# A change to a kernel

A Trainium2 kernel in raw Bass. Each change is traced through the code before it is run; then its result is given, and at the end why.

## The inputs

From the reference program:

~~~python
kernel_name = 'mk_prb_d2_jaxref_r8_d96c57'
~~~

The reference program's inputs, by name, type and shape:

~~~text
L0_attn_x: float32 [4, 1024, 128]
L0_attn_W_qkv: float32 [128, 384]
L0_attn_W_o: float32 [128, 128]
L0_ffn_wqkv: float32 [2, 128, 1536]
L0_ffn_q_scale: float32 [2, 64]
L0_ffn_k_scale: float32 [2, 64]
L0_ffn_wo: float32 [2, 512, 128]
L0_ffn_ln_g: float32 [2, 128]
L0_ffn_ln_b: float32 [2, 128]
L0_ffn_w1: float32 [2, 128, 682]
L0_ffn_b1: float32 [2, 682]
L0_ffn_w2: float32 [2, 341, 128]
L0_ffn_b2: float32 [2, 128]
L1_attn_Wq: float32 [128, 128]
L1_attn_Wk: float32 [128, 128]
L1_attn_Wv: float32 [128, 128]
L1_attn_Wo: float32 [128, 128]
L1_ffn_gate_w: float32 [8, 128]
L1_ffn_gate_b: float32 [8]
L1_ffn_w1: float32 [8, 128, 512]
L1_ffn_b1: float32 [8, 512]
L1_ffn_w2: float32 [8, 512, 128]
L1_ffn_b2: float32 [8, 128]
~~~

## The kernel

This version passes the check below. Parts that the changes do not touch are left out, as marked.

~~~python
import math
from contextlib import ExitStack
import numpy as np
import concourse.bass as bass
from concourse import mybir
F32 = mybir.dt.float32
BF16 = mybir.dt.bfloat16
U32 = mybir.dt.uint32
ALU = mybir.AluOpType
ACT = mybir.ActivationFunctionType
AX = mybir.AxisListType
B, T, D = 4, 1024, 128
NT = T // 128
H, DH = 16, 8
HG, GH = 4, 4
SLOT = 32
# ... lines 17 to 23 left out
M_ROW = 64
Q_PART = [0, 0, 1, 1, 0, 2]
K_PART = [0, 1, 0, 1, 2, 0]
def constant_arrays():
# ... lines 28 to 47 left out
    t = np.arange(T, dtype=np.float32)
# ... lines 49 to 51 left out
    power = ((t - T // 2) / np.float32(WIN // 2)).astype(np.float32)
# ... lines 53 to 55 left out
    tabs = np.stack([np.cos(fr) * sc * 8.0, np.sin(fr) * sc * sign * 8.0,
# ... lines 57 to 59 left out
def build(nc, a, c, out):
    ctx = ExitStack()
    with ctx:
        taken = {}
        def sb(name, shape, dt=F32, where=ctx):
            taken[name] = taken.get(name, 0) + 1
            return where.enter_context(nc.sbuf_tensor(name if taken[name] == 1 else f"{name}_{taken[name]}", shape, dt))
        sems = {}
        def S(name):
            if name not in sems:
                sems[name] = ctx.enter_context(nc.semaphore(name))
# ... lines 71 to 77 stand in the diff
        w_out1 = sb("w_out1", [128, D])
        w_qkv = sb("w_qkv", [128, DEPTH, 3 * INNER])
        w_o = sb("w_o", [128, DEPTH, 4, D])
        w_up = sb("w_up", [128, DEPTH, 2 * HID])
# ... lines 82 to 89 left out
        ident = sb("ident", [128, 128])
        identb = sb("identb", [128, 128], BF16)
        causalb = sb("causalb", [128, 2, 128], BF16)
        keep = sb("keep", [128, 128])
        windowb = sb("windowb", [128, 2, 4, 128], BF16)
        head_of = sb("head_of", [128, H])
        rope = sb("rope", [128, 2, T])
# ... lines 97 to 102 stand in the diff
        hT = sb("hT", [128, T])
        def chain(eng, sem):
            n = [0]
            def link(ins):
                n[0] += 1
                ins.then_inc(sem, 1)
                eng.wait_ge(sem, n[0])
            return link
        def end_phase():
            nc.all_engine_barrier()
            nums = sorted(s.num for s in sems.values())
            assert nums[-1] - nums[0] == len(nums) - 1
            nc.gpsimd.sem_clear(range(nums[0], nums[-1] + 1))
            nc.all_engine_barrier()
        with ExitStack() as tmp:
# ... lines 118 to 121 left out
            loads = [
                (w_attn0[:], a["w_attn0"]), (w_out0[:], a["w_out0"]), (w_attn1[:], a["w_attn1"]), (w_out1[:], a["w_out1"]),
# ... lines 124 to 128 left out
                (ident[:], c["ident"]), (causalf[:], c["causal"]), (keep[:], c["keep"]), (windowf[:], c["window"]),
                (head_of[:], c["head_of"]), (rope[:], c["rope"]), (xposf[:], c["xpos"]),
                (scales[:], a["scales"].partition_broadcast(128)),
            ]
            with nc.Block() as block:
                @block.sync
                def _(sp):
                    for dst, src in loads:
                        sp.dma_start(dst, src).then_inc(S("weights_in"), 16)
                    sp.wait_ge(S("weights_in"), 16 * len(loads))
                @block.gpsimd
                def _(pool):
                    pool.memset(tie[:], 1.0).then_inc(S("tie"), 1)
                    pool.wait_ge(S("tie"), 1)
                    pool.affine_select(out=tie[:], in_=tie[:], compare_op=ALU.is_gt, fill=0.0,
# ... lines 144 to 149 stand in the diff
                    dve.tensor_copy(identb[:], ident[:])
                    dve.tensor_copy(causalb[:], causalf[:])
                    for r in range(4):
                        dve.tensor_copy(windowb[:, :, r, :], windowf[:])
                    for l in range(DEPTH):
                        for k in range(4):
                            dve.tensor_tensor(xpos[:, l, k], xposf[:, k], scales[:, l, k].unsqueeze(1).to_broadcast([128, NT, LD]), ALU.mult)
        end_phase()
        def layer_norm(block, x, dst, ready, tag, before_pow=None):
            @block.vector
            def _(dve):
                link = chain(dve, S(tag + "_dve"))
# ... lines 162 to 168 left out
                dve.tensor_scalar(var_eps[:], mean_var[:, :, 1], 1e-5, None, ALU.add).then_inc(S(tag + "_var"), 1)
                dve.wait_ge(S(tag + "_rstd"), 1)
                for i in range(NT):
                    dve.tensor_scalar(dst[:, i, :], x[:, i, :], mean_var[:, i, 0:1], rstd[:, i:i + 1],
                                      ALU.subtract, ALU.mult).then_inc(S(tag + "_normed"), 1)
            @block.gpsimd
            def _(pool):
                if before_pow:
                    before_pow(pool)
                pool.wait_ge(S(tag + "_var"), 1)
                pool.tensor_tensor(rstd[:], var_eps[:], minus_half[:, 0:NT], ALU.pow).then_inc(S(tag + "_rstd"), 1)
# ... lines 180 to 183 left out
        def shifted_evac(eng, copy, bank, half, sem):
            t0 = 512 * half
            copy(hT[0:64, t0:t0 + 512], PS[0:64, bank, :])
            n = 512 if half == 0 else 511
# ... lines 188 to 286 stand in the diff
            with nc.Block() as block:
                @block.sync
                def _(sp):
                    sp.dma_start(x_tok[:], x_dram[b]).then_inc(S("x_in"), 16)
                layer_norm(block, x_tok, xs_tok, lambda dve: dve.wait_ge(S("x_in"), 16), "ln0")
                @block.tensor
                def _(pe):
                    for i in range(NT):
                        pe.wait_ge(S("ln0_normed"), i + 1)
                        last = pe.transpose(PS[:, i // 4, 128 * (i % 4):128 * (i % 4) + 128], xs_tok[:, i, :], ident[:])
                        if i % 4 == 3:
                            last.then_inc(S("xT_bank"), 1)
                @block.scalar
                def _(act):
                    for j in range(2):
                        act.wait_ge(S("xT_bank"), j + 1)
                        act.activation(xT[:, 512 * j:512 * j + 512], PS[:, j, :], ACT.Copy)
            end_phase()
            with ExitStack() as tmp:
                Vst = sb("Vst", [128, NT, H, SLOT], F32, tmp)
# ... lines 307 to 362 stand in the diff
                            last = pe.matmul(PS[:, m % 3, 0:hi - lo], Qs[:, g % 3, h, 128 * i:128 * i + 128], Ks[:, g % 3, h, lo:hi],
                                             start=True, stop=not diag)
                            if diag:
# ... lines 366 to 377 stand in the diff
                            if diag:
# ... lines 379 to 506 stand in the diff
                    NV = 4
                    raw = sb("raw", [128, 2, 3, INNER], F32, tmp)
                    sq = sb("sq", [128, 2, INNER], F32, tmp)
                    ra = sb("ra", [128, 2, INNER], F32, tmp)
# ... lines 511 to 515 left out
                    kT = sb("kT", [128, 4, WIN + T], F32, tmp)
# ... lines 517 to 524 left out
                    with nc.Block() as block:
# ... lines 526 to 529 left out
                        def _(pe):
                            for i in range(NT):
                                pe.transpose(PS[:, i // 4, 128 * (i % 4):128 * (i % 4) + 128], xs_tok[:, i, :], ident[:]).then_inc(S("h_turned"), 1)
                            def project_qk(i):
# ... lines 534 to 540 left out
                                last.then_inc(S("qk_made"), 1)
                            def project_v(i):
# ... lines 543 to 546 left out
                                pe.matmul(PS[:, 2, :], hT[:, 128 * i:128 * i + 128], w_qkv[:, l, 2 * INNER:3 * INNER], start=True, stop=True).then_inc(S("v_made"), 1)
# ... lines 548 to 591 left out
                            def values(g, i):
# ... lines 593 to 634 left out
                        def _(act):
# ... lines 636 to 638 left out
                            def raw_qk(i):
                                act.wait_ge(S("qk_made"), i + 1)
                                if i >= 2:
                                    act.wait_ge(S("rot"), 2 * (i - 1))
                                act.activation(raw[:, i % 2, 0:2].rearrange("p n d -> p (n d)"), PS[:, 0:2, :].rearrange("p n d -> p (n d)"), ACT.Copy).then_inc(S("raw_qk"), 1)
# ... lines 644 to 647 left out
                            def raw_v(i):
                                act.wait_ge(S("v_made"), i + 1)
# ... lines 650 to 652 left out
                                act.activation(raw[:, i % 2, 2], PS[:, 2, :], ACT.Copy).then_inc(S("raw_v"), 1)
                            def weights_out(g, i):
                                act.wait_ge(S(f"turned_p{g}"), i + 1)
                                act.activation(PT[:, 4 * g:4 * g + 4].rearrange("p k t -> p (k t)"), PS[:, 3 + g, :], ACT.Copy).then_inc(S(f"p_features{g}"), 1)
                            def q_out(i):
                                act.wait_ge(S("turned_qk0"), i + 1)
                                act.activation(qT[:, i % 2].rearrange("p k t -> p (k t)"), PS[:, 3, :], ACT.Copy).then_inc(S("qk_features0"), 1)
                            def k_out(i):
                                act.wait_ge(S("turned_qk1"), i + 1)
                                act.activation(kT[:, :, WIN + 128 * i:WIN + 128 * i + 128], PS[:, 4, :].rearrange("p (k t) -> p k t", k=4), ACT.Copy).then_inc(S("qk_features1"), 1)
# ... lines 663 to 667 left out
                            for s in range(NT + 2):
# ... lines 669 to 672 left out
                                if s >= 2:
                                    act.wait_ge(S("o_turned"), s - 1)
                                    act.activation(oT[:].rearrange("p k t -> p (k t)"), PS[:, 3, :], ACT.Copy).then_inc(S("o_features"), 1)
# ... lines 676 to 681 left out
                                if s < NT:
                                    act.wait_ge(S("less_max"), s + 1)
                                    act.activation(sm[:, s % 2], sm[:, s % 2], ACT.Exp).then_inc(S("p"), 1)
# ... lines 685 to 687 left out
                        def _(dve):
# ... lines 689 to 695 left out
                            def rotate(i):
                                dve.wait_ge(S("sq"), i + 1)
                                dve.reduce_sum(ss[:], sq[:].rearrange("p n (h d) -> p n h d", h=LH), AX.X).then_inc(S("ss"), 1)
                                if i:
                                    dve.wait_ge(S("qk"), i)
                                for n in range(2):
# ... lines 702 to 705 left out
                                    dve.tensor_tensor(rb[:, n].rearrange("p (h a d) -> p h a d", h=LH, a=2), x[:, :, ::-1, :], sin, ALU.mult).then_inc(S("rot"), 1)
# ... lines 707 to 711 left out
                                dve.tensor_tensor(qk[:].rearrange("p n (h d) -> p (n h) d", h=LH), ra[:].rearrange("p n (h d) -> p (n h) d", h=LH),
                                                  nrm[:].rearrange("p n h -> p (n h)").unsqueeze(2).to_broadcast([128, 2 * LH, LD]), ALU.mult).then_inc(S("qk"), 1)
# ... lines 714 to 734 left out
                            for s in range(NT + 2):
# ... lines 736 to 741 left out
                                if s >= 2:
                                    dve.wait_ge(S("back"), s - 1)
                                    dve.tensor_tensor(xs_tok[:, s - 2, :], xs_tok[:, s - 2, :], PS[:, 7, 512 - D:512], ALU.add).then_inc(S("xs"), 1)
# ... lines 745 to 768 left out
                with ExitStack() as tmp:
# ... lines 770 to 773 left out
                    with nc.Block() as block:
                        @block.sync
                        def _(sp):
                            sp.dma_start(hs[1:128, :, 64:], xs_tok[0:127, :, 64:]).then_inc(S("shift"), 16)
                            sp.dma_start(hs[0:1, 1:, 64:], xs_tok[127:128, 0:NT - 1, 64:]).then_inc(S("shift"), 16)
# ... lines 779 to 814 left out
                        def _(act):
                            for n in range(6):
                                cw = HID_CHUNKS[n % 3][1]
                                act.wait_ge(S("up"), n + 1)
                                if n >= 2:
                                    act.wait_ge(S("hid"), n - 1)
                                act.activation(gl[0:cw, n % 2, :], PS[0:cw, 3 + 2 * (n % 2), :], ACT.Gelu, bias=b_up[0:cw, l, 1, n % 3:n % 3 + 1]).then_inc(S("gelu"), 1)
                        @block.vector
                        def _(dve):
                            for j in range(2):
                                dve.wait_ge(S("hn_turned"), j + 1)
                                dve.tensor_scalar(hn[:, 512 * j:512 * j + 512], PS[:, j, :], ln_gb[:, l, 0:1], ln_gb[:, l, 1:2], ALU.mult, ALU.add).then_inc(S("hn"), 1)
                            dve.tensor_tensor(xs_tok[:], xs_tok[:], b_down[:, l].unsqueeze(1).to_broadcast([128, NT, D]), ALU.add).then_inc(S("xb"), 1)
# ... lines 828 to 843 left out
                def _(pe):
                    for i in range(NT):
                        pe.wait_ge(S("ln1_normed"), i + 1)
                        last = pe.transpose(PS[:, i // 4, 128 * (i % 4):128 * (i % 4) + 128], xs_tok[:, i, :], ident[:])
                        if i % 4 == 3:
                            last.then_inc(S("xT_bank"), 1)
                @block.scalar
                def _(act):
                    for j in range(2):
                        act.wait_ge(S("xT_bank"), j + 1)
                        act.activation(xT[:, 512 * j:512 * j + 512], PS[:, j, :], ACT.Copy)
            end_phase()
            with ExitStack() as tmp:
# ... lines 857 to 867 left out
                Vst = sb("Vst1", [128, NT, H, SLOT], F32, tmp)
                r_q = sb("r_q", [128, T], F32, tmp)
                r_k = sb("r_k", [128, T], F32, tmp)
                QT = 256
                Qs = sb("Qs1", [128, 2, H, QT], BF16, tmp)
                Ks = sb("Ks1", [128, 2, H, QT], BF16, tmp)
                scr = sb("scr1", [128, 2, T], F32, tmp)
                parts = sb("parts1", [128, 2, 3, T], BF16, tmp)
                O = sb("O1", [128, HG, 128], F32, tmp)
                y_tok = sb("y_tok1", [128, 2, D], F32, tmp)
                den = sb("den1", [128, HG, GH], F32, tmp)
                yT = sb("yT1", [128, 128], F32, tmp)
# ... lines 880 to 886 left out
                ROTS = [(n, j) for j in range(2) for n in range(2)]
# ... lines 888 to 902 left out
                order = [(step, k) for _, step, k in sorted(places)]
# ... lines 904 to 907 left out
                with nc.Block() as block:
                    @block.tensor
                    def _(pe):
# ... lines 911 to 914 left out
                        def rotate(r):
                            n, j = ROTS[r]
                            if r >= 2:
                                pe.wait_ge(S("rotated"), r - 1)
                            for k in range(2):
                                last = pe.matmul(PS[:, 3 + 2 * (r % 2) + k, :], w_attn1[:, 2 * n + k, :], xT[:, 512 * j:512 * j + 512], start=True, stop=True)
                            last.then_inc(S("qk_made"), 1)
# ... lines 922 to 999 left out
                        def turn_out(i):
                            pe.wait_ge(S("O_copied"), i + 1)
                            if i:
                                pe.wait_ge(S("x_added"), x_adds["project_y", i - 1])
                            for g in range(HG):
                                last = pe.transpose(PS[:, 7, 128 * g:128 * g + 128], O[:, g, :], ident[:])
                            last.then_inc(S("O_turned"), 1)
                        def turn_y(i):
                            pe.wait_ge(S("y"), i + 1)
                            pe.transpose(PS[:, 7, 0:128], y_tok[:, i % 2, :], ident[:]).then_inc(S("y_turned"), 1)
                        def project_y(i):
                            pe.wait_ge(S("yT"), i + 1)
                            pe.matmul(PS[:, 7, 0:D], yT[:], w_out1[:], start=True, stop=True).then_inc(S("y_projected"), 1)
# ... lines 1013 to 1076 left out
                    def _(dve):
# ... lines 1078 to 1101 left out
                        def rotate(r):
# ... lines 1103 to 1107 left out
                            dve.tensor_tensor(q, turned[:, 0], turned[:, 1], ALU.add).then_inc(S("rotated"), 1)
                            dve.wait_ge(S("rotated"), r + 1)
                            dve.tensor_scalar(scr[:, n, 512 * j:512 * j + 512], q, 0.0, None, ALU.min).then_inc(S("phi_in"), 1)
                        def phi(r):
# ... lines 1112 to 1115 left out
                            dve.scalar_tensor_tensor(q, q, 0.0, s, ALU.max, ALU.add).then_inc(S("phi"), 1)
# ... lines 1117 to 1121 left out
                            dve.tensor_copy(p[2], s).then_inc(S("parts"), 1)
# ... lines 1123 to 1149 left out
                        def normalise(i):
# ... lines 1151 to 1188 left out
                    def _(pool):
                        pool.memset(Qs[:].bitcast(U32), 0).then_inc(S("zeroed"), 1)
                        pool.memset(Ks[:].bitcast(U32), 0).then_inc(S("zeroed"), 1)
                        pool.memset(Vst[:, :, :, DH:SLOT], 0.0).then_inc(S("zeroed"), 1)
                        pool.wait_ge(S("zeroed"), 3)
                        pool.memset(Vst[:, :, :, DH:DH + 1], 1.0).then_inc(S("zeroed"), 2)
                    @block.sync
                    def _(sp):
                        def parts_out(r):
# ... lines 1198 to 1273 left out
~~~

## The check

Each version is built for the chip and then run in the instruction-level simulator with its race detector on. The run must end, and the outputs must be finite and agree with the reference within bounds. A version can fail by a data race, a semaphore race, a deadlock, NaN or inf, wrong values, a read of memory that it has not written, or a refusal by the build. The simulator fills memory that was never written with NaN and refuses most reads of bytes that still belong to an earlier tile.

## Change 1, to the kernel above

~~~diff
--- before.py
+++ after.py
@@ -71,7 +71,7 @@
             return sems[name]
         PS = ctx.enter_context(nc.psum_tensor("PS", [128, 8, 512], F32))
         parts_dram = nc.dram_tensor("parts_dram", (2, 128, 3, T), BF16, kind="Internal").ap()
-        max_dram = nc.dram_tensor("max_dram", (HG, 3, GH * NT, 128), BF16, kind="Internal").ap()
+        max_dram = nc.dram_tensor("max_dram", (HG, 2, 3, GH * 4, 128), BF16, kind="Internal").ap()
         w_attn0 = sb("w_attn0", [128, 5, D])
         w_out0 = sb("w_out0", [128, D])
         w_attn1 = sb("w_attn1", [128, 5, D])
@@ -97,6 +97,7 @@
         xpos = sb("xpos", [128, DEPTH, 4, NT, LD])
         minus_half = sb("minus_half", [128, 2 * LH])
         tie = sb("tie", [128, E, E])
+        zero = sb("zero", [128, 1])
         x_tok = sb("x_tok", [128, NT, D])
         xs_tok = sb("xs_tok", [128, NT, D])
         xT = sb("xT", [128, T])
@@ -144,6 +145,7 @@
                                        base=0, pattern=[[1, E], [-1, E]], channel_multiplier=0).then_inc(S("tie"), 1)
                     pool.wait_ge(S("tie"), 2)
                     pool.memset(minus_half[:], -0.5)
+                    pool.memset(zero[:], 0.0)
                 @block.vector
                 def _(dve):
                     dve.wait_ge(S("weights_in"), 16 * len(loads))
@@ -188,99 +190,10 @@
             return copy(hT[64:128, t0 + 1:t0 + 1 + n], PS[64:128, bank, 0:n])
         def act_copy(act):
             return lambda o, i: act.activation(o, i, ACT.Copy)
-        def projections(block, w, xT, phi, Vst, r_q, r_k, scr, parts, Qs, Ks):
-            @block.tensor
-            def _(pe):
-                for n in range(4):
-                    for j in range(2):
-                        last = pe.matmul(PS[:, 2 * n + j, :], w[:, n, :], xT[:, 512 * j:512 * j + 512], start=True, stop=True)
-                    last.then_inc(S("proj"), 1)
-                pe.wait_ge(S("proj_read"), 1)
-                for i in range(NT):
-                    last = pe.matmul(PS[:, i // 4, 128 * (i % 4):128 * (i % 4) + 128], xT[:, 128 * i:128 * i + 128], w[:, 4, :], start=True, stop=True)
-                last.then_inc(S("proj_v"), 1)
-                if phi:
-                    pe.wait_ge(S("rotated"), 2)
-                    pe.wait_ge(S("v_out"), 1)
-                    for i in range(NT):
-                        last = pe.transpose(PS[:, i // 4, 128 * (i % 4):128 * (i % 4) + 128], r_k[:, 128 * i:128 * i + 128], ident[:])
-                    last.then_inc(S("k_turned"), 1)
-            @block.vector
-            def _(dve):
-                link = chain(dve, S("proj_dve"))
-                for n, r in enumerate((r_q, r_k)):
-                    dve.wait_ge(S("proj"), 2 * n + 1)
-                    dve.tensor_tensor(scr[:, 0], PS[:, 4 * n:4 * n + 2, :].rearrange("p a b -> p (a b)"), rope[:, 0], ALU.mult).then_inc(S("proj_read"), 1)
-                    dve.wait_ge(S("proj"), 2 * n + 2)
-                    dve.wait_ge(S("proj_read"), n + 1)
-                    link(dve.tensor_tensor(scr[:, 1], PS[:, 4 * n + 2:4 * n + 4, :].rearrange("p a b -> p (a b)"), rope[:, 1], ALU.mult))
-                    if phi:
-                        link(dve.tensor_tensor(r[:], scr[:, 0], scr[:, 1], ALU.add))
-                        dve.tensor_scalar(scr[:, 0], r[:], 0.0, None, ALU.min).then_inc(S("phi_in"), 1)
-                        dve.wait_ge(S("phi_out"), n + 1)
-                        dve.scalar_tensor_tensor(r[:], r[:], 0.0, scr[:, 1], ALU.max, ALU.add).then_inc(S("rotated"), 1)
-                    else:
-                        dve.tensor_tensor(r[:], scr[:, 0], scr[:, 1], ALU.add).then_inc(S("rotated"), 1)
-                    dve.wait_ge(S("rotated"), n + 1)
-                    link(dve.tensor_copy(parts[:, n, 0], r[:]))
-                    link(dve.tensor_tensor(scr[:, 0], r[:], parts[:, n, 0], ALU.subtract))
-                    link(dve.tensor_copy(parts[:, n, 1], scr[:, 0]))
-                    link(dve.tensor_tensor(scr[:, 1], scr[:, 0], parts[:, n, 1], ALU.subtract))
-                    dve.tensor_copy(parts[:, n, 2], scr[:, 1]).then_inc(S("parts"), 1)
-                    dve.wait_ge(S("parts"), n + 1)
-            @block.scalar
-            def _(act):
-                if phi:
-                    for n in range(2):
-                        act.wait_ge(S("phi_in"), n + 1)
-                        act.activation(scr[:, 1], scr[:, 0], ACT.Exp).then_inc(S("phi_out"), 1)
-                act.wait_ge(S("proj_v"), 1)
-                for j in range(2):
-                    last = act.activation(Vst[:, 4 * j:4 * j + 4, :, 0:DH],
-                                          PS[:, j, :].rearrange("p (i h d) -> p i h d", i=4, h=H), ACT.Copy)
-                last.then_inc(S("v_out"), 1)
-            @block.sync
-            def _(sp):
-                for n in range(2):
-                    sp.wait_ge(S("parts"), n + 1)
-                    sp.dma_start(parts_dram[n], parts[:, n]).then_inc(S("parts_out"), 16)
-                sp.wait_ge(S("parts_out"), 32)
-            @block.gpsimd
-            def _(pool):
-                pool.memset(Qs[:].bitcast(U32), 0)
-                pool.memset(Ks[:].bitcast(U32), 0).then_inc(S("zeroed"), 1)
-                pool.memset(Vst[:, :, :, DH:SLOT], 0.0).then_inc(S("zeroed"), 1)
-                pool.wait_ge(S("zeroed"), 2)
-                pool.memset(Vst[:, :, :, DH:DH + 1], 1.0).then_inc(S("zeroed"), 1)
-                if not phi:
-                    pool.wait_ge(S("zeroed"), 3)
-                    pool.memset(Ks[M_ROW:M_ROW + 3], 1.0)
         def restack(sp, dst, n, g, head0, heads, t0, tn, sem):
             part = (Q_PART, K_PART)[n][g]
             src = parts_dram[n].rearrange("(h d) j t -> d h j t", d=DH)[:, head0:head0 + heads, part, t0:t0 + tn]
             sp.dma_start(dst[DH * g:DH * g + DH], src).then_inc(sem, 16)
-        def out_projection(pe_wait, block, y_tok, yT, w, dst, tag):
-            @block.tensor
-            def _(pe):
-                pe_wait(pe)
-                for i in range(NT):
-                    last = pe.transpose(PS[:, i // 4, 128 * (i % 4):128 * (i % 4) + 128], y_tok[:, i, :], ident[:])
-                last.then_inc(S(tag + "_turned"), 1)
-                pe.wait_ge(S(tag + "_yT"), 2)
-                for i in range(NT):
-                    last = pe.matmul(PS[:, 2 + i // 4, 128 * (i % 4):128 * (i % 4) + 128], yT[:, 128 * i:128 * i + 128], w[:], start=True, stop=True)
-                last.then_inc(S(tag + "_out"), 1)
-            @block.scalar
-            def _(act):
-                act.wait_ge(S(tag + "_turned"), 1)
-                for j in range(2):
-                    act.activation(yT[:, 512 * j:512 * j + 512], PS[:, j, :], ACT.Copy).then_inc(S(tag + "_yT"), 1)
-            @block.vector
-            def _(dve):
-                dve.wait_ge(S(tag + "_out"), 1)
-                for j in range(2):
-                    dve.tensor_tensor(dst[:, 4 * j:4 * j + 4, :], x_tok[:, 4 * j:4 * j + 4, :],
-                                      PS[:, 2 + j, :].rearrange("p (i d) -> p i d", i=4), ALU.add)
         x_dram = a["x"].rearrange("b (i p) d -> b p i d", p=128)
         out_dram = out.rearrange("b (i p) d -> b p i d", p=128)
         with nc.Fori(0, B) as b:
@@ -307,56 +220,84 @@
                 y_tok = sb("y_tok", [128, NT, D], F32, tmp)
                 Qs = sb("Qs", [128, 3, GH, T], BF16, tmp)
                 Ks = sb("Ks", [128, 3, GH, T], BF16, tmp)
-                with ExitStack() as tmp2:
-                    scr = sb("scr", [128, 2, T], F32, tmp2)
-                    r_qk = sb("r_qk", [128, T], F32, tmp2)
-                    parts = sb("parts", [128, 2, 3, T], BF16, tmp2)
-                    with nc.Block() as block:
-                        projections(block, w_attn0, xT, False, Vst, r_qk, r_qk, scr, parts, Qs, Ks)
-                    end_phase()
+                parts = sb("parts", [128, 2, 3, T], BF16, tmp)
                 NP = 8
                 P = sb("P", [128, NP, 512], F32, tmp)
                 O = sb("O", [128, T], F32, tmp)
                 yT = sb("yT", [128, T], F32, tmp)
-                mx = sb("mx", [128, 2, GH, NT, 2], F32, tmp)
-                mT = sb("mT", [GH * NT, 128], F32, tmp)
-                mT2 = sb("mT2", [GH * NT, 128], F32, tmp)
-                m_parts = sb("m_parts", [GH * NT, 3, 128], BF16, tmp)
+                mx = sb("mx", [128, 2, GH, 4, 2], F32, tmp)
+                mT = sb("mT", [GH * 4, 128], F32, tmp)
+                mT2 = sb("mT2", [GH * 4, 128], F32, tmp)
+                m_parts = sb("m_parts", [GH * 4, 3, 128], BF16, tmp)
                 den = sb("den", [128, 4, GH], F32, tmp)
-                zero_rows = sb("zero_rows", [3, GH, T], BF16, tmp)
-                tiles = [(i, lo, min(lo + 512, 128 * (i + 1))) for i in range(NT) for lo in range(0, 128 * (i + 1), 512)]
-                units1 = [(h, *t) for h in range(GH) for t in tiles]
-                blocks2 = [(i, max(lo, 128 * i), lo + 512) for i in range(NT) for lo in (0, 512) if lo + 512 > 128 * i]
-                U1, U2 = len(units1), len(blocks2) * GH
-                assert U1 == U2
-                U = U1
-                N_UNITS = HG * U
-                LEAD = U + 16
-                order = []
-                for m in range(N_UNITS + LEAD + 12):
+                ROTS = [(n, j) for j in range(2) for n in range(2)]
+                STAGES = [(g, j) for g in range(HG) for j in range(2)]
+                units1 = [(G, h, i, lo, min(lo + 512, 128 * (i + 1)))
+                          for G, (g, j) in enumerate(STAGES) for i in range(4 * j, 4 * j + 4)
+                          for lo in range(0, 128 * (i + 1), 512) for h in range(GH)]
+                units2 = [(G, h, i, max(512 * j, 128 * i), 512 * (j + 1))
+                          for G, (g, j) in enumerate(STAGES) for i in range(4 * j + 4) for h in range(GH)]
+                N_UNITS = len(units1)
+                assert N_UNITS == len(units2)
+                end1 = [sum(u[0] <= G for u in units1) for G in range(len(STAGES))]
+                end2 = [sum(u[0] <= G for u in units2) for G in range(len(STAGES))]
+                LEAD = max(e - f for e, f in zip(end1, [0] + end2)) + 14
+                order = [("rotate", 0), ("v", 0), ("rotate", 1), ("v", 1), ("rotate", 2), ("rotate", 3)]
+                for m in range(N_UNITS + LEAD + 9):
                     n = m - LEAD
                     if m < N_UNITS:
                         order.append(("max", m))
-                    g, r = divmod(m - 3, U)
-                    if r == U - 1 and 0 <= g < HG:
-                        order.append(("turn_max", g))
+                    if m - 2 in end1:
+                        order.append(("turn_max", end1.index(m - 2)))
                     if 0 <= n < N_UNITS:
                         order.append(("key", n))
-                    if GH <= n and n % GH == 0 and n // GH <= N_UNITS // GH:
+                    if GH <= n and n % GH == 0 and n <= N_UNITS:
                         order.append(("values", n // GH - 1))
-                    for j in range(2):
-                        g, r = divmod(n - 6 - 4 * j, U)
-                        if r == 0 and 1 <= g:
-                            order.append(("turn_out", (g - 1, j)))
+                    if n - 6 in end2:
+                        order.append(("turn_out", end2.index(n - 6)))
+                    if n - 12 == end2[-2]:
+                        order.append(("turn_y", 0))
+                    if n - 16 == end2[-2]:
+                        order.append(("project_y", 0))
+                order += [("turn_y", 1), ("project_y", 1)]
+                bank7 = [x for x in order if x[0] in ("turn_max", "turn_out")]
                 with nc.Block() as block:
+                    def stack(eng, G):
+                        g, j = STAGES[G]
+                        eng.wait_ge(S(f"parts_out{j}"), 32)
+                        if g < 3:
+                            eng.wait_ge(S("q_zeroed"), g + 1)
+                            eng.wait_ge(S("k_zeroed"), g + 1)
+                        else:
+                            eng.wait_ge(S("key_scores"), end2[1])
+                        for k in range(6):
+                            restack(eng, Qs[:, g % 3, :, 512 * j:512 * j + 512], 0, k, GH * g, GH, 512 * j, 512, S(f"stacked{G}"))
+                            restack(eng, Ks[:, g % 3, :, 512 * j:512 * j + 512], 1, k, GH * g, GH, 512 * j, 512, S(f"stacked{G}"))
                     @block.tensor
                     def _(pe):
+                        def rotate(r):
+                            n, j = ROTS[r]
+                            if r >= 2:
+                                pe.wait_ge(S("rotated"), r - 1)
+                            for k in range(2):
+                                last = pe.matmul(PS[:, 3 + 2 * (r % 2) + k, :], w_attn0[:, 2 * n + k, :], xT[:, 512 * j:512 * j + 512], start=True, stop=True)
+                            last.then_inc(S("qk_made"), 1)
+                        def v(j):
+                            if j:
+                                pe.wait_ge(S("v_out"), 1)
+                            for k in range(4):
+                                i = 4 * j + k
+                                last = pe.matmul(PS[:, 7, 128 * k:128 * k + 128], xT[:, 128 * i:128 * i + 128], w_attn0[:, 4, :], start=True, stop=True)
+                            last.then_inc(S("v_made"), 1)
                         def max_scores(m):
-                            g, u = divmod(m, U)
-                            h, i, lo, hi = units1[u]
-                            if u == 0:
-                                pe.wait_ge(S(f"q_in{g}"), 16 * 7)
-                                pe.wait_ge(S(f"k_in{g}"), 16 * 6)
+                            G, h, i, lo, hi = units1[m]
+                            g, j = STAGES[G]
+                            if m in [0] + end1:
+                                pe.wait_ge(S(f"stacked{G}"), 16 * 12)
+                                if j == 0 and g < 3:
+                                    pe.wait_ge(S("k_ones"), g + 1)
+                                elif j == 0:
+                                    pe.wait_ge(S("max_rows_zero"), 1)
                             if m >= 3:
                                 pe.wait_ge(S("max_read"), m - 2)
                             diag = hi == 128 * (i + 1)
@@ -366,12 +307,14 @@
                                 last = pe.matmul(PS[:, m % 3, hi - lo - 128:hi - lo], identb[:], causalb[:, 0, :], start=False, stop=True)
                             last.then_inc(S("max_scores"), 1)
                         def key_scores(n):
-                            g, u = divmod(n, U)
-                            (i, lo, hi), h = blocks2[u // GH], u % GH
-                            if u == 0:
-                                pe.wait_ge(S("m_in"), 16 * (g + 1))
+                            G, h, i, lo, hi = units2[n]
+                            g, j = STAGES[G]
+                            if n in [0] + end2:
+                                pe.wait_ge(S(f"m_in{G}"), 16)
                             if n >= 2:
                                 pe.wait_ge(S("exp"), n - 1)
+                            else:
+                                pe.wait_ge(S("rotated"), 4)
                             diag = lo == 128 * i
                             last = pe.matmul(PS[:, 3 + n % 2, 0:hi - lo], Ks[:, g % 3, h, 128 * i:128 * i + 128], Qs[:, g % 3, h, lo:hi],
                                              start=True, stop=not diag)
@@ -379,128 +322,174 @@
                                 last = pe.matmul(PS[:, 3 + n % 2, 0:128], identb[:], causalb[:, 1, :], start=False, stop=True)
                             last.then_inc(S("key_scores"), 1)
                         def values(v):
-                            g, k = divmod(v, len(blocks2))
-                            i, lo, hi = blocks2[k]
+                            G, _, i, lo, hi = units2[GH * v]
+                            g, j = STAGES[G]
+                            if v == 0:
+                                pe.wait_ge(S("v_ready"), 2)
                             pe.wait_ge(S("exp"), GH * (v + 1))
-                            if k == 0 and g:
-                                pe.wait_ge(S("O_copied"), g)
-                            bank = lo // 512
+                            if i == 0 and g:
+                                pe.wait_ge(S("O_copied"), G - 1)
                             for h in range(GH):
-                                last = pe.matmul(PS[SLOT * h:SLOT * h + SLOT, 5 + bank, lo - 512 * bank:hi - 512 * bank],
+                                last = pe.matmul(PS[SLOT * h:SLOT * h + SLOT, 5 + j, lo - 512 * j:hi - 512 * j],
                                                  Vst[:, i, GH * g + h, :], P[:, (GH * v + h) % NP, 0:hi - lo],
-                                                 start=(i == 0), stop=(i == (3, NT - 1)[bank]))
+                                                 start=(i == 0), stop=(i == 4 * j + 3))
                             last.then_inc(S("values"), 1)
-                        def turn_max(g):
-                            pe.wait_ge(S("mx"), g + 1)
-                            if g == 1:
-                                pe.wait_ge(S("mT_read"), 1)
-                            if g >= 2:
-                                pe.wait_ge(S("y"), 2 * (g - 1))
-                            pe.transpose(PS[0:GH * NT, 7, 0:128], mx[:, g % 2, :, :, 0], ident[:]).then_inc(S("m_turned"), 1)
-                        def turn_out(g, j):
-                            pe.wait_ge(S("O_copied"), g + 1)
-                            pe.wait_ge(S("mT_read"), min(g + 2, HG))
-                            if 2 * g + j:
-                                pe.wait_ge(S("y"), 2 * g + j)
+                        def wait_bank7(step, k):
+                            n = bank7.index((step, k))
+                            if n:
+                                pe.wait_ge(S("bank7_read"), n)
+                            else:
+                                pe.wait_ge(S("v_out"), 2)
+                        def turn_max(G):
+                            g, j = STAGES[G]
+                            pe.wait_ge(S("max_read"), end1[G])
+                            if j:
+                                pe.wait_ge(S("joined"), g + 1)
+                            wait_bank7("turn_max", G)
+                            pe.transpose(PS[0:GH * 4, 7, 0:128], mx[:, G % 2, :, :, 0], ident[:]).then_inc(S("m_turned"), 1)
+                        def turn_out(G):
+                            pe.wait_ge(S("O_copied"), G + 1)
+                            wait_bank7("turn_out", G)
+                            for k in range(4):
+                                i = 4 * STAGES[G][1] + k
+                                last = pe.transpose(PS[:, 7, 128 * k:128 * k + 128], O[:, 128 * i:128 * i + 128], ident[:])
+                            last.then_inc(S("O_turned"), 1)
+                        def turn_y(j):
+                            pe.wait_ge(S("max_read"), N_UNITS)
+                            pe.wait_ge(S("bank7_read"), bank7.index(("turn_out", 2 * HG - 2 + j)) + 1)
+                            for k in range(4):
+                                last = pe.transpose(PS[:, j, 128 * k:128 * k + 128], y_tok[:, 4 * j + k, :], ident[:])
+                            last.then_inc(S("y_turned"), 1)
+                        def project_y(j):
+                            pe.wait_ge(S("yT"), j + 1)
                             for k in range(4):
                                 i = 4 * j + k
-                                last = pe.transpose(PS[:, 7, 128 * k:128 * k + 128], O[:, 128 * i:128 * i + 128], ident[:])
-                            last.then_inc(S("O_turned"), 1)
+                                last = pe.matmul(PS[:, 2 - 2 * j, 128 * k:128 * k + 128], yT[:, 128 * i:128 * i + 128], w_out0[:], start=True, stop=True)
+                            last.then_inc(S("y_projected"), 1)
+                        steps = {"rotate": rotate, "v": v, "max": max_scores, "key": key_scores, "values": values,
+                                 "turn_max": turn_max, "turn_out": turn_out, "turn_y": turn_y, "project_y": project_y}
                         for step, k in order:
-                            if step == "max":
-                                max_scores(k)
-                            elif step == "key":
-                                key_scores(k)
-                            elif step == "values":
-                                values(k)
-                            elif step == "turn_max":
-                                turn_max(k)
-                            else:
-                                turn_out(*k)
+                            steps[step](k)
                     @block.vector
                     def _(dve):
                         link = chain(dve, S("attn_dve"))
+                        def rotate(r):
+                            n, j = ROTS[r]
+                            t = slice(512 * j, 512 * j + 512)
+                            dve.wait_ge(S("qk_made"), r + 1)
+                            dve.tensor_tensor(P[:, 0], PS[:, 3 + 2 * (r % 2), :], rope[:, 0, t], ALU.mult)
+                            link(dve.tensor_tensor(P[:, 1], PS[:, 4 + 2 * (r % 2), :], rope[:, 1, t], ALU.mult))
+                            dve.tensor_tensor(P[:, 2], P[:, 0], P[:, 1], ALU.add).then_inc(S("rotated"), 1)
+                            dve.wait_ge(S("rotated"), r + 1)
+                            link(dve.tensor_copy(parts[:, n, 0, t], P[:, 2]))
+                            link(dve.tensor_tensor(P[:, 0], P[:, 2], parts[:, n, 0, t], ALU.subtract))
+                            link(dve.tensor_copy(parts[:, n, 1, t], P[:, 0]))
+                            link(dve.tensor_tensor(P[:, 1], P[:, 0], parts[:, n, 1, t], ALU.subtract))
+                            dve.tensor_copy(parts[:, n, 2, t], P[:, 1]).then_inc(S("parts"), 1)
+                            dve.wait_ge(S("parts"), r + 1)
                         def maxima(m):
-                            g, u = divmod(m, U)
-                            h, i, lo, hi = units1[u]
-                            if u == 0 and g >= 2:
-                                dve.wait_ge(S("m_turned"), g - 1)
+                            G, h, i, lo, hi = units1[m]
+                            if m in end1 and G >= 2:
+                                dve.wait_ge(S("m_turned"), G - 1)
                             dve.wait_ge(S("max_scores"), m + 1)
-                            dve.reduce_max(mx[:, g % 2, h, i, lo // 512:lo // 512 + 1], PS[:, m % 3, 0:hi - lo], AX.X).then_inc(S("max_read"), 1)
-                        def join(g):
-                            dve.wait_ge(S("max_read"), (g + 1) * U)
-                            dve.tensor_tensor(mx[:, g % 2, :, 4:, 0], mx[:, g % 2, :, 4:, 0], mx[:, g % 2, :, 4:, 1], ALU.max).then_inc(S("mx"), 1)
-                        def split(g):
-                            dve.wait_ge(S("m_turned"), g + 1)
-                            if g:
-                                dve.wait_ge(S("m_out"), 16 * g)
-                            link(dve.tensor_scalar(mT[:], PS[0:GH * NT, 7, 0:128], -1.0, None, ALU.mult))
-                            dve.tensor_copy(m_parts[:, 0], mT[:]).then_inc(S("mT_read"), 1)
-                            dve.wait_ge(S("mT_read"), g + 1)
+                            dve.reduce_max(mx[:, G % 2, h, i % 4, lo // 512:lo // 512 + 1], PS[:, m % 3, 0:hi - lo], AX.X).then_inc(S("max_read"), 1)
+                            if m + 1 in end1:
+                                dve.wait_ge(S("max_read"), m + 1)
+                                if STAGES[G][1]:
+                                    dve.tensor_tensor(mx[:, G % 2, :, :, 0], mx[:, G % 2, :, :, 0], mx[:, G % 2, :, :, 1], ALU.max).then_inc(S("joined"), 1)
+                        def split(G):
+                            dve.wait_ge(S("m_turned"), G + 1)
+                            if G:
+                                dve.wait_ge(S("m_out"), 16 * G)
+                            n = bank7.index(("turn_max", G))
+                            dve.tensor_scalar(mT[:], PS[0:GH * 4, 7, 0:128], -1.0, None, ALU.mult).then_inc(S("bank7_read"), 1)
+                            dve.wait_ge(S("bank7_read"), n + 1)
+                            link(dve.tensor_copy(m_parts[:, 0], mT[:]))
                             link(dve.tensor_tensor(mT2[:], mT[:], m_parts[:, 0], ALU.subtract))
                             link(dve.tensor_copy(m_parts[:, 1], mT2[:]))
                             link(dve.tensor_tensor(mT[:], mT2[:], m_parts[:, 1], ALU.subtract))
                             dve.tensor_copy(m_parts[:, 2], mT[:]).then_inc(S("m_parts"), 1)
-                            dve.wait_ge(S("m_parts"), g + 1)
-                        def normalise(g, j):
-                            dve.wait_ge(S("O_turned"), 2 * g + j + 1)
+                            dve.wait_ge(S("m_parts"), G + 1)
+                        def normalise(G):
+                            g, j = STAGES[G]
+                            dve.wait_ge(S("O_turned"), G + 1)
                             o = PS[:, 7, :].rearrange("p (i h s) -> p i h s", i=4, h=GH)
                             link(dve.reciprocal(den[:], o[:, :, :, DH]))
                             dve.tensor_tensor(y_tok[:, 4 * j:4 * j + 4, 32 * g:32 * g + 32].rearrange("p i (h d) -> p i h d", h=GH),
-                                              o[:, :, :, 0:DH], den[:].unsqueeze(3).to_broadcast([128, 4, GH, DH]), ALU.mult).then_inc(S("y"), 1)
-                            dve.wait_ge(S("y"), 2 * g + j + 1)
+                                              o[:, :, :, 0:DH], den[:].unsqueeze(3).to_broadcast([128, 4, GH, DH]), ALU.mult).then_inc(S("bank7_read"), 1)
+                            dve.wait_ge(S("bank7_read"), bank7.index(("turn_out", G)) + 1)
+                        def add_y(j):
+                            dve.wait_ge(S("y_projected"), j + 1)
+                            dve.tensor_tensor(x_tok[:, 4 * j:4 * j + 4, :], x_tok[:, 4 * j:4 * j + 4, :],
+                                              PS[:, 2 - 2 * j, :].rearrange("p (i d) -> p i d", i=4), ALU.add)
+                        steps = {"rotate": rotate, "max": maxima, "turn_max": split, "turn_out": normalise, "project_y": add_y}
                         for step, k in order:
-                            if step == "max":
-                                maxima(k)
-                                if k % U == U - 1:
-                                    join(k // U)
-                            elif step == "turn_max":
-                                split(k)
-                            elif step == "turn_out":
-                                normalise(*k)
+                            if step in steps:
+                                steps[step](k)
                     @block.scalar
                     def _(act):
-                        def copy_out(act, g):
-                            act.wait_ge(S("values"), (g + 1) * len(blocks2))
-                            if g:
-                                act.wait_ge(S("O_turned"), 2 * g)
-                            act.activation(O[:], PS[:, 5:7, :].rearrange("p a b -> p (a b)"), ACT.Copy).then_inc(S("O_copied"), 1)
-                        for n in range(N_UNITS):
-                            g, u = divmod(n, U)
-                            i, lo, hi = blocks2[u // GH]
-                            if u == 2 and g:
-                                copy_out(act, g - 1)
+                        for g in range(3):
+                            act.activation(Ks[:, g].rearrange("p h t -> p (h t)").bitcast(F32), zero[:].to_broadcast([128, GH * T // 2]), ACT.Copy).then_inc(S("k_zeroed"), 1)
+                            if g < 2:
+                                act.wait_ge(S("v_made"), g + 1)
+                                act.activation(Vst[:, 4 * g:4 * g + 4, :, 0:DH],
+                                               PS[:, 7, :].rearrange("p (i h d) -> p i h d", i=4, h=H), ACT.Copy).then_inc(S("v_out"), 1)
+                        for G in (2, 3, 4, 5):
+                            stack(act, G)
+                        def exp(n):
+                            G, h, i, lo, hi = units2[n]
+                            if n == 0:
+                                act.wait_ge(S("parts"), 4)
                             act.wait_ge(S("key_scores"), n + 1)
                             if n >= NP:
                                 act.wait_ge(S("values"), (n - NP) // GH + 1)
                             act.activation(P[:, n % NP, 0:hi - lo], PS[:, 3 + n % 2, 0:hi - lo], ACT.Exp,
                                            scale=1.0 / math.sqrt(DH)).then_inc(S("exp"), 1)
-                        copy_out(act, HG - 1)
+                        def copy_out(G):
+                            j = STAGES[G][1]
+                            act.wait_ge(S("values"), end2[G] // GH)
+                            if G >= 2:
+                                act.wait_ge(S("O_turned"), G - 1)
+                            act.activation(O[:, 512 * j:512 * j + 512], PS[:, 5 + j, :], ACT.Copy).then_inc(S("O_copied"), 1)
+                        for step, k in order:
+                            if step == "key":
+                                if k - 2 in end2:
+                                    copy_out(end2.index(k - 2))
+                                exp(k)
+                            elif step == "turn_out" and k == len(STAGES) - 1:
+                                copy_out(k)
+                            elif step == "turn_y":
+                                act.wait_ge(S("y_turned"), k + 1)
+                                act.activation(yT[:, 512 * k:512 * k + 512], PS[:, k, :], ACT.Copy).then_inc(S("yT"), 1)
                     @block.gpsimd
                     def _(pool):
-                        pool.memset(zero_rows[:], 0.0).then_inc(S("zero_rows"), 1)
+                        for g in range(3):
+                            pool.memset(Qs[:, g].bitcast(U32), 0).then_inc(S("q_zeroed"), 1)
+                            pool.wait_ge(S("q_zeroed"), g + 1)
+                            pool.wait_ge(S("k_zeroed"), g + 1)
+                            pool.memset(Ks[M_ROW:M_ROW + 3, g], 1.0).then_inc(S("k_ones"), 1)
+                            pool.wait_ge(S("k_ones"), g + 1)
+                        pool.memset(Vst[:, :, :, DH:SLOT], 0.0).then_inc(S("v_ready"), 1)
+                        pool.wait_ge(S("v_ready"), 1)
+                        pool.memset(Vst[:, :, :, DH:DH + 1], 1.0).then_inc(S("v_ready"), 1)
+                        pool.wait_ge(S("key_scores"), end2[1])
+                        pool.memset(Qs[M_ROW:M_ROW + 3, 0].bitcast(U32), 0).then_inc(S("max_rows_zero"), 1)
                     @block.sync
                     def _(sp):
-                        def stack(g):
-                            if g >= 3:
-                                sp.wait_ge(S("key_scores"), (g - 2) * U)
-                            sp.dma_start(Qs[M_ROW:M_ROW + 3, g % 3], zero_rows[:]).then_inc(S(f"q_in{g}"), 16)
-                            for k in range(6):
-                                restack(sp, Qs[:, g % 3], 0, k, GH * g, GH, 0, T, S(f"q_in{g}"))
-                                restack(sp, Ks[:, g % 3], 1, k, GH * g, GH, 0, T, S(f"k_in{g}"))
-                        sp.wait_ge(S("zero_rows"), 1)
-                        for g in range(3):
-                            stack(g)
-                        for g in range(HG):
-                            sp.wait_ge(S("m_parts"), g + 1)
-                            sp.dma_start(max_dram[g].rearrange("j r t -> r j t"), m_parts[:]).then_inc(S("m_out"), 16)
-                            sp.wait_ge(S("m_out"), 16 * (g + 1))
-                            sp.dma_start(Qs[M_ROW:M_ROW + 3, g % 3], max_dram[g].rearrange("j (h i) t -> j h (i t)", h=GH)).then_inc(S("m_in"), 16)
-                            if g == 1:
-                                stack(3)
-                end_phase()
-                with nc.Block() as block:
-                    out_projection(lambda pe: None, block, y_tok, yT, w_out0, x_tok, "o0")
+                        for j in range(2):
+                            for r in (2 * j, 2 * j + 1):
+                                n = ROTS[r][0]
+                                sp.wait_ge(S("parts"), r + 1)
+                                sp.dma_start(parts_dram[n, :, :, 512 * j:512 * j + 512], parts[:, n, :, 512 * j:512 * j + 512]).then_inc(S(f"parts_out{j}"), 16)
+                            stack(sp, j)
+                        for G, (g, j) in enumerate(STAGES):
+                            sp.wait_ge(S("m_parts"), G + 1)
+                            sp.dma_start(max_dram[g, j].rearrange("k r t -> r k t"), m_parts[:]).then_inc(S("m_out"), 16)
+                            sp.wait_ge(S("m_out"), 16 * (G + 1))
+                            sp.dma_start(Qs[M_ROW:M_ROW + 3, g % 3, :, 512 * j:512 * j + 512], max_dram[g, j].rearrange("k (h i) t -> k h (i t)", h=GH)).then_inc(S(f"m_in{G}"), 16)
+                            if G == 3:
+                                stack(sp, 6)
+                                stack(sp, 7)
                 end_phase()
             for l in range(DEPTH):
                 with ExitStack() as tmp:
~~~

### Trace

1. Hunks in order.
   - `max_dram` becomes (HG, 2, 3, 16, 128).
   - New `zero` [128,1], written by Pool in the setup phase.
   - `projections` and `out_projection` are removed.
   - The first attention phase becomes one block with 8 stages (g, j). PSUM: rotate in banks 3-6, v in 7, max scores in 0-2, key scores in 3-4, values in 5+j, turns in 7, output projection in 0-2.
   - New order list; `mx`, `mT`, `m_parts` shrink; `parts` now lives for the whole phase.
   - New semaphores: `stacked{G}`, `m_in{G}`, `q_zeroed`, `k_zeroed`, `k_ones`, `v_ready`, `max_rows_zero`, `bank7_read`, `joined`.
   - Stacking DMAs are issued from both SP and ACT; ACT zeroes `Ks`.

2. Order list by hand. For j=0, `units1` has 4 i x 1 lo x 4 h = 16; for j=1, 4 x 2 x 4 = 32. `units2` gives 16 and 32 too. So end1 = end2 = 16, 48, 64, 96, 112, 144, 160, 192, and the assert holds. The largest e-f is 32, so LEAD = 46. Stage G's first key comes at m = end2[G-1]+46, at least end1[G]+14; its turn_max is at end1[G]+2, so it is earlier. The loop reaches n = 200: last values at n=192, last turn_out at 198, turn_y 0 at 172, project_y 0 at 176. Nothing is dropped.

3. Do SP and the reused slot 0 deadlock? `stack(sp, 6)` runs after G=3's transfer and waits key_scores >= 48. Key 47 is at m=93; max of stage 6 starts at m=144, where `stacked6` and `max_rows_zero` are first needed. Split 5 (m=146) needs m_out 80, which follows the stacks. Both waits depend only on earlier PE work. No cycle.

4. Startup. PE runs rotate 0, v 0, rotate 1, v 1, rotate 2, rotate 3. v 1 waits v_out 1; ACT gives it after its first `k_zeroed` and v_made 1, before any `stack(act, G)`. Rotate 2 waits rotated 1. Pool waits k_zeroed g+1, and ACT's stacks wait q_zeroed 2 and 3; q_zeroed 3 needs k_zeroed 2, already issued by ACT. Stack 3 needs parts_out1, which needs DVE's four rotates and SP, whose stack 0 comes first and waits q_zeroed 1 and k_zeroed 1. It ends.

5. Rotate scratch. `P[:, 0]` is multiplied without an increment, then `link(... P[:, 1] ...)` waits for the later DVE instruction, then the add reads both. Is the first product covered? The Trainium skill's PSUM page calls the VectorE queue strict FIFO, and its VectorE page says one intervening DVE op removes the stale read; here a completion wait on the following op stands between as well. Rotate r+1 overwrites `P[:, 0]` only after `parts` r+1. ACT's first exp into P waits parts 4. Closed.

6. Zeroing. ACT writes `Ks[:, g]` as 2048 fp32 zeros per partition from `zero[:].to_broadcast`, where 4*1024/2 = 2048 matches. `zero` is written by Pool before `end_phase()`'s barrier. ACT may read and write SBUF. Pool's `Ks[M_ROW:M_ROW+3, g]` ones wait k_zeroed g+1. Restacks touch rows 0-47 only and wait both zeroings. PE waits 16*12 = 192 on `stacked{G}`, exactly 12 DMAs, plus `k_ones`. All 128 contraction rows are therefore written.

7. Rows 64-66 of Qs. Max scores need them zero. For G even, the m_in transfer writes columns 0:512 while max of stage G+1 reads columns 512 and up: disjoint bytes. For g=3, Pool clears slot 0 after key_scores 48, when every reader of m_in0 and m_in1 has finished, and PE waits `max_rows_zero` before stage 6. m_in6 follows via max, split and m_parts. Ones in Ks row 64 of slot 0 persist, because restack never writes that row.

8. Is slot 0 overwritten under a max read? Max of stages 0 and 1 ends at m=47; key 47 is at m=93 on PE, whose matmuls complete in program order by the TensorE page. Closed by the key_scores 48 wait.

9. Maxima. Slot G%2 is rewritten at the start of G>=2 after m_turned G-1, which is the transpose of G-2. For j=1 each i in 4..7 has lo 0 and 512, so both entries are written before `joined`; turn_max waits joined g+1. For j=0 only entry 0 is read. The transposed row is h*4+i; `k (h i) t -> k h (i t)` returns [3,4,512], matching the Qs slice.

10. `m_parts` reuse: split G waits m_out 16*G, and SP has one such DMA outstanding at a time, so no other increment fills the count. `parts_out{j}` is awaited at its full total, 32. Each `m_in{G}` has one DMA. Every DMA count is awaited before the end-of-phase clear.

11. Bank 7. v 1 waits v_out 1; the first turn_max waits v_out 2; every later user waits `bank7_read` n, which DVE increments in the same list order from split and normalise. DVE takes those steps in PE's relative order, so the nth increment belongs to the nth use. No bank conflict.

12. Banks 3-6. Rotate 2 and 3 reuse pairs after rotated 1 and 2. Keys 0 and 1 wait rotated 4; later keys wait exp n-1. The values for i=0 cover the whole 512 columns in both j, and start clears the bank's `has_written` bits for each head's own quadrant. Stop falls at i=3 or 7. Stage G>=2 waits O_copied G-1, the copy of stage G-2 in the same bank. `Vst` is ready through v_out 2 and v_ready 2.

13. copy_out G sits before exp end2[G]+2 and waits values end2[G]/4. For G=0 that is values 4, issued at n=16, which needs exp 16 only. O's half is reused after O_turned G-1. G=7 is copied at its turn_out step, after values 48. No cycle.

14. Output. turn_y 0 waits max_read 192 and normalise 6, so all four g slices of `y_tok` rows 0-3 are written. It uses bank 0; project_y 0 bank 2; turn_y 1 bank 1; project_y 1 bank 0, whose ACT read ended at yT 1, which PE awaited. add_y waits y_projected. ACT, PE and DVE meet these steps in one order.

15. Diagonals: for j=1 and i<4, lo=512 differs from 128*i, so no mask; i=4 gives 512 and masks. Correct.

16. Space: old later-scope total is 35136 bytes; the new one is 12288+16384+8192+256+512+512+768+64 = 38976, plus 4 for `zero`. Growth is 3844 bytes per partition; the resident total has constants in left-out lines and cannot be formed exactly. Layer 1 shows its own rotate and project_y; no printed line still calls the removed helpers.

17. Nothing found stands open. The riskiest new access is the reuse of slot 0 of Qs and Ks for the last head group; `eng.wait_ge(S("key_scores"), end2[1])` and `max_rows_zero` close it. Residual doubt lies in the left-out lines and the space total. A pass is the forecast.

Verdict before the run: it passes the check (chance of passing: 83 in 100).

### Result

The version passed the check.

## Why change 1 passed

A near version failed with a data race:

~~~text
RaceCondition: Serialization hazard (Pool instruction with Q7 core 4 writing SBUF partitions 64-79 then Pool instruction with Q7 core 0 writing SBUF partitions 64-79): the earlier instruction is Pool instruction #12 and engine Pool is only synchronized with Pool instructions through #11 when the current instruction issues; two Q7 cores both reading, or both writing, the same 16 SBUF partitions at the same time can corrupt data and hang the Pool engine (seen on trn2 hardware). Make the Pool engine wait for the earlier instruction's completion before it issues the current one.
Earlier instruction:
[cut]
~~~

From that version to this one:

~~~diff
--- before.py
+++ after.py
@@ -464,13 +464,10 @@
                     @block.gpsimd
                     def _(pool):
-                        def one_rows(g):
+                        for g in range(3):
+                            pool.memset(Qs[:, g].bitcast(U32), 0).then_inc(S("q_zeroed"), 1)
+                            pool.wait_ge(S("q_zeroed"), g + 1)
                             pool.wait_ge(S("k_zeroed"), g + 1)
                             pool.memset(Ks[M_ROW:M_ROW + 3, g], 1.0).then_inc(S("k_ones"), 1)
-                        pool.memset(Qs[:, 0].bitcast(U32), 0).then_inc(S("q_zeroed"), 1)
-                        one_rows(0)
-                        for g in (1, 2):
-                            pool.memset(Qs[:, g].bitcast(U32), 0).then_inc(S("q_zeroed"), 1)
-                        for g in (1, 2):
-                            one_rows(g)
+                            pool.wait_ge(S("k_ones"), g + 1)
                         pool.memset(Vst[:, :, :, DH:SLOT], 0.0).then_inc(S("v_ready"), 1)
                         pool.wait_ge(S("v_ready"), 1)
~~~

The easiest place to break is Pool's alternation of full-height and three-row memsets. `pool.memset(Qs[:, g].bitcast(U32), 0)` starts at partition 0, so core 4 writes 64-79. `pool.memset(Ks[M_ROW:M_ROW + 3, g], 1.0)` starts at partition 64, so core 0 serves that group. The tensors differ, yet two cores would write the same 16 partitions.

The rule comes from the message: Pool must wait for the earlier instruction's completion. The Trainium skill's GPSIMD page adds that consecutive Pool instructions are no barrier between cores.

`pool.wait_ge(S("q_zeroed"), g + 1)` orders the first memset before the second, and `pool.wait_ge(S("k_ones"), g + 1)` orders the second before the next full-height one. In the near version `one_rows` waited only for `k_zeroed`, which ACT increments and which says nothing about Pool's own memset. The message's core 4 then core 0 is likely `Qs[:, 0]` followed by `one_rows(0)`; the pair is not named.

The last Pool memset also starts at partition 64. `pool.wait_ge(S("key_scores"), end2[1])` covers it: values(0) waits `v_ready` 2 and stands before key 47 on PE.

On a chip. No chip run of this version is shown, and a pass in the simulator leaves that open.

The trace in hindsight. The forecast was right. Steps 3, 4 and 11 to 14 support the pass for waits and banks, and their counts recompute. Step 6 came nearest the decisive place but set down only that the `Ks` ones wait for `k_zeroed` g+1. It left out Pool's own `q_zeroed` and `k_ones` waits, and no step asked which Q7 cores two neighbouring Pool memsets use. Step 7 closed the last Pool clear for its readers and for m_in6, not against Pool's own earlier memsets. Step 16's sums, 35136 and 38976, recompute; its total rested on left-out lines, and the pass settles that the kernel fits. Step 17's named risk, slot 0, is sound but is not where the near version broke.

To carry over. When a change adds Pool memsets with different start partitions, count the Q7 cores from each start and require a Pool wait that proves the earlier memset complete, or an explicit drain, wherever different cores write the same 16 partitions, even in different tensors. A wait on another engine's semaphore serves only if it follows that completion.
